# A change to a kernel

A Trainium2 kernel in raw Bass. Each change is traced through the code before it is run; then its result is given, and at the end why.

## The inputs

From the reference program:

~~~python
kernel_name = 'mk_xattn_ffn_d2_seqx_r8_80cbb8'
~~~

The reference program's inputs, by name, type and shape:

~~~text
x: float32 [32, 64, 256]
ctx_2048: float32 [32, 64, 256]
mask_BxS2_ik0: int32 [32, 64]
L0_xattn_Wq: float32 [256, 256]
L0_xattn_Wg: float32 [256, 256]
L0_xattn_bg: float32 [256]
L0_xattn_Wkv: float32 [512, 256]
L0_xattn_Wo: float32 [256, 256]
L0_ffn_gate_w: float32 [8, 256]
L0_ffn_w_gate: float32 [8, 128, 256]
L0_ffn_w_up: float32 [8, 128, 256]
L0_ffn_w_down: float32 [8, 256, 128]
L0_ffn_sh_gate: float32 [256, 256]
L0_ffn_sh_up: float32 [256, 256]
L0_ffn_sh_down: float32 [256, 256]
L0_ffn_se_gate_w: float32 [1, 256]
L1_xattn_Wq: float32 [256, 256]
L1_xattn_bq: float32 [256]
L1_xattn_Wk: float32 [256, 256]
L1_xattn_bk: float32 [256]
L1_xattn_Wv: float32 [256, 256]
L1_xattn_bv: float32 [256]
L1_xattn_Wo: float32 [256, 256]
L1_xattn_bo: float32 [256]
L1_xattn_ln_gamma: float32 [256]
L1_xattn_ln_beta: float32 [256]
L1_xattn_residual_scale: float32 []
L1_ffn_W0: float32 [1024, 256]
L1_ffn_bias0: float32 [1024]
L1_ffn_W1: float32 [256, 1024]
L1_ffn_bias1: float32 [256]
~~~

## The kernel

This version passes the check below. Parts that the changes do not touch are left out, as marked.

~~~python
from contextlib import ExitStack
import numpy as np
import concourse.bass as bass
from concourse import mybir
F32 = mybir.dt.float32
F32R = mybir.dt.float32r
F16 = mybir.dt.float16
I32 = mybir.dt.int32
U32 = mybir.dt.uint32
ALU = mybir.AluOpType
ACT = mybir.ActivationFunctionType
AXIS = mybir.AxisListType
# ... lines 13 to 15 left out
TILES = TOKENS // P
# ... lines 17 to 56 left out
FFN_USED = KC * W1_COLS + (EXPERTS + SH // P) * D
FFN_CHUNK = -(-FFN_USED // TILES // 2) * 2
FFN_COLS = FFN_CHUNK * TILES
# ... lines 60 to 64 left out
L1_CHUNK = L1_COLS // TILES
# ... lines 66 to 70 left out
X_T, X_Q, X_O, X_C, X_S = 0, 3, 4, 5, (6, 1)
X_K, X_V = (7, 2), (6, 1)
M_T, M_H, M_O = 5, (1, 2, 3, 6), 7
class Slot:
# ... lines 75 to 82 left out
    def is_at(self, at):
        return isinstance(self.at, int) and self.at == at
# ... lines 85 to 87 left out
def after(eng, sem, t, back=0, base=0, per=1, extra=0):
    if isinstance(t, int) and t - back < 0:
        if base:
            eng.wait_ge(sem, base)
        return
    eng.wait_ge(sem, t * per + (base + per * (1 - back) + extra))
def build(nc, A, out):
    xs_d = nc.dram_tensor("xs_rows", (XROWS, D), F32, kind="Internal").ap()
    ys_d = nc.dram_tensor("ys_rows", (BLOCKS * P, D), F32, kind="Internal").ap()
    with ExitStack() as ctx:
        def sb(name, shape, dt=F32):
            return ctx.enter_context(nc.sbuf_tensor(name, shape, dt))
        def sem(name):
            return ctx.enter_context(nc.semaphore(name))
        x = sb("x", [P, TILES, D])
        raw = sb("raw", [P, L0_COLS])
# ... lines 104 to 167 left out
                at += n
            assert at <= arena.shape[1], at
            return parts
        def ring(ap):
            return ap.rearrange("p (r n) -> p r n", r=2)
        xTh, xTl, aTh, aTl = map(ring, carve(ar, [512] * 4))
        cTh, cTl = carve(ar, [2048, 1536, 512, 512])[2:]
        cTh, cTl = ring(cTh), ring(cTl)
        (mX,) = map(ring, carve(ar, [1024]))
        (xn,) = map(ring, carve(af, [512]))
        _, ek, rk, eq, rq, kk, qq, thg, ag, vx, smat, az = carve(af, [512] * 9 + [2 * 2 * VC, 4 * 2 * VC, D])
        ek, rk, kk, thg, ag, vx = map(ring, (ek, rk, kk, thg, ag, vx))
        vx = [vx[:, r, :].rearrange("p (c n) -> p c n", c=2) for r in range(2)]
        smat = smat.rearrange("p (r b n) -> p r b n", r=2, b=2)
        xT2h, xT2l = (w[:, 0:KC * TOKENS].rearrange("p (c n) -> p c n", c=KC) for w in (w1h, w1l))
        xn2 = [rows_early[:, i, :] for i in range(6)] + [rows_late[:, i, :] for i in range(2)]
        route_sc = raw[:, 1476:1636].rearrange("p (t n) -> p t n", n=ROUTES)
        top_v = raw[:, 1636:1764].rearrange("p (t n) -> p t n", n=8)
        picks = raw[:, 1764:2020].rearrange("p (k t e) -> p k t e", k=2, e=EXPERTS)
        member = raw[:, 2020:2148].rearrange("p (t e) -> p t e", e=EXPERTS)
        place = raw[:, 2148:2276].rearrange("p (t e) -> p t e", e=EXPERTS)
        picked = raw[:, 2276:2532].rearrange("p (k t e) -> p k t e", k=2, e=EXPERTS)
        _, hid, _, cmp, zeros = carve(af, [512, 3 * 512, 3584, 896, D])
        hid = hid.rearrange("p (r n) -> p r n", r=3)
        cmp = cmp[:, 0:2 * BLOCKS * EXPERTS].rearrange("p (r b e) -> p r b e", r=2, e=EXPERTS)
        hTh, hTl = (w[:, 0:2048].rearrange("p (r m n) -> p r m n", r=2, m=2) for w in (w0h, w0l))
        _, gub, _, xb = carve(af, [512, 512, 1024, 2048])
        xb = xb.rearrange("p (r b n) -> p r b n", r=4, b=2)
        gub = gub.rearrange("p (r b n) -> p r b n", r=2, b=2)
        yb = ring(raw[:, 1024:2048])
        _, bxh, bxl, bhh, _, bhl = carve(ar, [1024, 1024, 1024, 512, 1024, 512])
        bxh, bxl, bhh, bhl = map(ring, (bxh, bxl, bhh, bhl))
        gy = [raw[:, r * 2 * D:(r + 1) * 2 * D].rearrange("p (k n) -> p k n", k=2) for r in range(2)]
        gy += [rows_early[:, 2 * r:2 * r + 2, :] for r in range(3)] + [rows_late[:, :, :]]
        _, pp, cn, _, dl = map(ring, carve(af, [1536, 2048, 512, 1344, 512]))
        dn = carve(af, [5952, 768])[1].rearrange("p (r n) -> p r n", r=3)
        assert 2 * FFN_CHUNK <= 964 and 2532 <= L0_COLS
        qb = raw[:, 1024:2048]
        qb = qb.rearrange("p (r c b j q) -> p r c b j q", r=2, c=KC, b=2, j=2)
        w0h_kept, w0l_kept, wfh0, wfh1, wfh2, wfl0, wfl1, wfl2 = kept
        NKB, NVB = 4 * 2 * P, 4 * PAIRS * PVC
        kb_at = [(wfh0, 0), (wfh0, NKB), (wfh2, 0), (wfh2, NKB), (wfh1, 0), (wfl0, 0), (wfl1, 0), (wfl2, 0)]
        vb_at = [(w0h_kept, 0), (w0h_kept, NVB), (w0l_kept, 0), (w0l_kept, NVB)] + [(w, NKB) for w, _ in kb_at[4:]]
        kb = [w[:, a:a + NKB].rearrange("p (r c b h k) -> p r c b h k", r=2, c=KC, b=2, h=2) for w, a in kb_at]
        vb_flat = [w[:, a:a + NVB] for w, a in vb_at]
        vb = [w.rearrange("p (r b g n) -> p r b g n", r=2, b=2, g=PAIRS) for w in vb_flat]
        ctx_pair = [ctx_raw[:, :, :], ring(af[:, 1024:1536])]
        cT_pair = [(cTh, cTl), (ring(ctx_odd[:, 0:512]), ring(ctx_odd[:, 512:1024])), (aTh, aTl)]
        pp = [pp[:, r, :].rearrange("p (b i n) -> p b i n", b=2, i=2) for r in range(2)]
        mx16 = raw[:, 2048:2304]
        md16, me16, mo = carve(af, [512, 2048, 256, 1024])[1:]
        mx16 = mx16.bitcast(F16).rearrange("p (r n) -> p r n", r=2)
        md16 = md16.bitcast(F16).rearrange("p (r n t) -> p r n t", r=2, n=NFF)
        me16 = me16.bitcast(F16).rearrange("p (k n) -> p k n", k=2)
        mo = mo.rearrange("p (r k n) -> p r k n", r=2, k=2)
        mX = [mX[:, r, :].rearrange("p (c t) -> p c t", c=KC) for r in range(2)]
        mD = [w[:, 0:NFF * 2 * P].rearrange("p (n t) -> p n t", n=NFF) for w in (w0h, w0l)]
        def wmat(h, l, at, k, n):
            return [w[:, at:at + k * n].rearrange("p (k n) -> p k n", k=k) for w in (h, l)]
        kvw, qw, gw, ow = (wmat(w0h, w0l, at, KC, n) for at, n in ((L0_KV, 512), (L0_Q, D), (L0_G, D), (L0_O, D)))
        downs = [w[2] for w in (wfh, wfl)]
        q1w, k1w, v1w, o1w = (wmat(w1h, w1l, at, KC, D) for at in (L1_Q, L1_K, L1_V, L1_O))
        m0w = wmat(w1h, w1l, L1_W0, KC, FF)
        m1w = wmat(w1h, w1l, L1_W1, NFF, D)
        x_in = [sem("x_ident_in"), sem("x_in_rest")]
        const_in, late_in = sem("const_x_in"), sem("late_in")
        w0_in = [sem(f"w0_in{i}") for i in range(5)]
        w0_hi, w0_lo = sem("w0_hi"), sem("w0_lo")
        ctx_in = [sem("ctx_in0"), sem("ctx_in1")]
        w_in = [sem("w_in0"), sem("w_in1")]
        setup_v, setup_p = sem("setup_vector"), sem("setup_pool")
        w_hi, w_lo = sem("weights_hi"), sem("weights_lo")
        ln_stat, ln_moment, ln_var, ln_rstd = sem("ln_stats"), sem("ln_moments"), sem("ln_var"), sem("ln_rstd")
        a_moments, a_shifted = sem("a_moments"), sem("a_shifted")
        xn_ready, xT_psum, xT_hi, xT_lo = sem("xn_ready"), sem("xT_psum"), sem("xT_hi"), sem("xT_lo")
        ctx_hi, ctx_lo = sem("ctx_hi"), sem("ctx_lo")
        x_done = [sem(f"x_done{i}") for i in range(3)]
        router_in = sem("router_weights_in")
        x_block_in = [sem(f"x_block_in{i}") for i in range(4)]
        y_stored = [sem(f"y_stored{i}") for i in range(2)]
        y_row_in = [sem(f"y_row_in{i}") for i in range(RING)]
        rows_scattered, tails_zeroed = [sem(f"rows_scattered{i}") for i in range(8)], sem("tails_zeroed")
        block = ctx.enter_context(nc.Block())
        def product(out_ap, left, right, first=True, last=True):
            (lh, ll), (rh, rl) = left, right
            nc.tensor.matmul(out_ap, lh, rh, start=first, stop=False)
            nc.tensor.matmul(out_ap, lh, rl, start=False, stop=False)
            return nc.tensor.matmul(out_ap, ll, rh, start=False, stop=last)
        def ln_stats(dve, t):
            dve.wait_ge(x_done[2], t + 1)
            if t < 2:
                dve.wait_ge(S2["x_moments"], 3 * TILES)
            else:
                dve.wait_ge(ln_var, t - 1)
            nc.vector.bn_stats(st[:, t % 2, :], x[:, t, :]).then_inc(ln_stat, 1)
        def ln_aggr(dve, t):
            dve.wait_ge(ln_stat, t + 1)
            nc.vector.bn_aggr(mv[:, t % 2, :], st[:, t % 2, :]).then_inc(ln_moment, 1)
        def ln_rstd_step(pool, t):
            r = t % 2
            pool.wait_ge(ln_moment, t + 1)
            nc.gpsimd.tensor_tensor(ve[:, r:r + 1], mv[:, r, 1:2], eps[:, 0:1], ALU.add).then_inc(ln_var, 1)
            pool.wait_ge(ln_var, t + 1)
            if t >= 2:
                pool.wait_ge(xn_ready, LN_BASE[3] + t - 1)
            nc.gpsimd.tensor_tensor(rstd[:, r:r + 1], ve[:, r:r + 1], mhalf[:, 0:1], ALU.pow).then_inc(ln_rstd, 1)
        def ln_norm(dve, t):
            r = t % 2
            dve.wait_ge(ln_rstd, t + 1)
            if t >= 2:
                dve.wait_ge(xT_psum, LN_BASE[3] + t - 1)
            nc.vector.tensor_scalar(mx16[:, r, :], x[:, t, :], mv[:, r, 0:1], rstd[:, r:r + 1],
                                    ALU.subtract, ALU.mult).then_inc(xn_ready, 1)
        def transpose_x(pe, stage, t, r, bank):
            base = LN_BASE[stage]
            after(pe, xn_ready, t, 0, base)
            after(pe, xT_lo, t, 1, base)
            for c in range(KC):
                last = nc.tensor.transpose(PS[:, bank, c * P:(c + 1) * P], xn[:, r, c * P:(c + 1) * P], ident[:, :])
            last.then_inc(xT_psum, 1)
        def xT_hi_step(act, stage, t, r, bank):
            base = LN_BASE[stage]
            after(act, xT_psum, t, 0, base)
            after(act, xT_lo, t, 2, base)
            nc.scalar.activation(xTh[:, :, r * P:(r + 1) * P], PS[:, bank, 0:D].rearrange("p (c t) -> p c t", c=KC),
                                 ACT.Copy).then_inc(xT_hi, 1)
        def xT_lo_step(dve, stage, t, r, bank):
            after(dve, xT_hi, t, 0, LN_BASE[stage])
            at = slice(r * P, (r + 1) * P)
            nc.vector.tensor_tensor(xTl[:, :, at], PS[:, bank, 0:D].rearrange("p (c t) -> p c t", c=KC),
                                    xTh[:, :, at].bitcast(F32), ALU.subtract).then_inc(xT_lo, 1)
        def xT(r, c):
            return [w[:, c, r * P:(r + 1) * P] for w in (xTh, xTl)]
# ... lines 301 to 308 left out
        def in_ring(eng, sems, t, r, before=0):
            eng.wait_ge(sems[r], t * 8 + (16 - 8 * r + 16 * before))
        def ctx_hi_step(act, t, r):
            in_ring(act, ctx_in, t, r)
            after(act, S0["kv_psum"], t, 2)
            after(act, ctx_lo, t, 2)
            nc.scalar.activation(cTh[:, :, r * P:(r + 1) * P], ctx_raw[:, r, :].rearrange("p (c t) -> p c t", c=KC),
                                 ACT.Copy).then_inc(ctx_hi, 1)
        def ctx_lo_step(pool, t, r):
            after(pool, ctx_hi, t)
            after(pool, S0["kv_psum"], t, 2)
# ... lines 320 to 332 left out
        def by_chunk(p):
            return ctx_pair[p % 2].rearrange("p r (c t) -> p c r t", c=KC)
        def ffn_pieces(t):
            at = t * FFN_CHUNK
            for part, (a, b) in enumerate(FFN_PARTS):
                first, last = max(a, at), min(b, at + FFN_CHUNK)
                if first < last:
                    yield part, slice(first - a, last - a), slice(first - at, last - at)
        def weights_hi_step(act, turn, t, r):
            in_ring(act, w_in, t, r, 8 * turn)
            if turn == 0:
                for part, to, at in ffn_pieces(t):
                    last = nc.scalar.activation(wfh[part][:, to], raw[:, r * FFN_CHUNK + at.start:r * FFN_CHUNK + at.stop],
                                                ACT.Copy)
            else:
                last = nc.scalar.activation(w1h[:, bass.ts(t, L1_CHUNK)], raw[:, r * FFN_CHUNK:r * FFN_CHUNK + L1_CHUNK],
                                            ACT.Copy)
            last.then_inc(w_hi, 1)
        def weights_lo_step(pool, turn, t, r):
            after(pool, w_hi, t, 0, TILES * turn)
            if turn == 0:
                for part, to, at in ffn_pieces(t):
                    last = nc.gpsimd.tensor_tensor(
                        wfl[part][:, to], raw[:, r * FFN_CHUNK + at.start:r * FFN_CHUNK + at.stop],
                        wfh[part][:, to].bitcast(F32), ALU.subtract)
            else:
                to = bass.ts(t, L1_CHUNK)
                last = nc.gpsimd.tensor_tensor(w1l[:, to], raw[:, r * FFN_CHUNK:r * FFN_CHUNK + L1_CHUNK],
                                               w1h[:, to].bitcast(F32), ALU.subtract)
            last.then_inc(w_lo, 1)
        S0 = {n: sem("s0_" + n) for n in (
            "kv_psum", "q_psum", "g_psum", "k_parts", "v_ready", "q_parts", "gate_tanh", "k_ready", "q_ready",
            "ktv_psum", "s_ready", "attn_psum", "den", "z", "az", "ag_ready", "agT_psum", "agT_hi", "agT_lo",
            "o_psum")}
        R = {n: sem("route_" + n) for n in (
            "setup", "weights_hi", "weights", "moments", "shift", "xn", "T", "hi", "lo", "psum", "scores", "top",
            "gap", "gap_e", "mix", "member", "carry", "rank_psum", "total_psum", "place", "table", "rows", "words", "tails", "first")}
        S1 = {n: sem("s1_" + n) for n in (
            "g_psum", "u_psum", "gate", "a", "h", "h_hi", "h_lo", "o_psum")}
        E = {n: sem("e_" + n) for n in (
            "T", "x_hi", "x_lo", "gu", "silu", "h", "hT", "h_hi", "h_lo", "y", "y_out")}
        x_shared = sem("x_shared")
        S2 = {n: sem("s2_" + n) for n in (
            "ctx_lo", "zeroed", "zeroed_dve", "q_psum", "k_psum", "v_psum", "q_ready", "kb_ready", "vb_ready", "scores_psum", "clipped", "probs", "pv_psum",
            "sums", "cn_ready", "cnT_psum", "cnT_hi", "cnT_lo", "o_psum", "delta", "x_moments", "d_moments",
            "shifted", "normed", "scaled", "beta")}
        S3 = {n: sem("s3_" + n) for n in (
            "x_ready", "h_psum", "gelu", "d_ready", "o_psum", "e16", "o_ready")}
        stored = [sem("stored0"), sem("stored1")]
        @block.sync
        def _(sp):
            def load(dst, src, s):
                sp.dma_start(dst, src).then_inc(s, 16)
            x_d = A["x"].rearrange("(t p) d -> p t d", p=P)
            load(x[:, 0:2, :], x_d[:, 0:2, :], x_in[0])
            load(ident[:, :], A["ident"], x_in[0])
            load(ctx_raw[:, 0, :], A["ctxT"][0], ctx_in[0])
            for i in range(4):
                load(raw[:, W0_AT[i]:W0_AT[i + 1]], A["w_l0"][:, W0_AT[i]:W0_AT[i + 1]], w0_in[i])
            load(bg_raw[:, :], A["bg"], const_in)
            load(x[:, 2:4, :], x_d[:, 2:4, :], const_in)
            load(blockmask[:, :], A["blockmask"], const_in)
            load(ctx_raw[:, 1, :], A["ctxT"][1], ctx_in[1])
            load(raw[:, W0_AT[4]:], A["w_l0"][:, W0_AT[4]:], w0_in[4])
# ... lines 397 to 418 stand in the diff
                    load_w(0, i * 2 + r, r)
            for r in range(2):
                load_w(0, TILES - 2 + r, r)
            sp.wait_ge(R["setup"], 2)
            load(xs_d[EXPERTS * REGION:, :].rearrange("(b p) d -> p b d", p=P),
                 zeros.unsqueeze(1).to_broadcast([P, TAIL, D]), tails_zeroed)
            def load_ctx_pair(p):
                if p == 0:
                    sp.wait_ge(ctx_lo, TILES)
                elif p == 1:
                    sp.wait_ge(S1["h_lo"], 2 * GROUPS_SH)
                else:
                    sp.wait_ge(*lo_done(p - 2))
                load(ctx_pair[p % 2], A["ctxT"][2 * p:2 * p + 2].rearrange("t p d -> p t d"), ctx_in[p % 2])
            load_ctx_pair(0)
            sp.wait_ge(R["tails"], 2)
            for e in range(EXPERTS):
                row = sp.value_load(tail_i[0:1, e:e + 1], min_val=0, max_val=XROWS - P)
                load(xs_d[bass.ds(row, P), :], zeros, tails_zeroed)
            sp.wait_ge(R["rows"], 1)
            places = {}
            def load_places(j):
                _, values = nc.values_load_multi_w_load_instructions(
                    row_i[0:1, 2 * j:2 * j + 2 * LOAD], engines=[mybir.EngineType.SP], min_val=0, max_val=XROWS - P,
                    skip_runtime_bounds_check_because="a block's row is a multiple of 128 under the number of rows")
                for k in range(LOAD):
                    places[j + k] = values[2 * k:2 * k + 2]
            def load_block(j):
                if j % LOAD == 0:
                    load_places(j)
                if j >= 4:
                    sp.wait_ge(E["T"], j - 3)
                for b, row in enumerate(places.pop(j)):
                    load(xb[:, j % 4, b, :], xs_d[bass.ds(row, P), :], x_block_in[j % 4])
            def store_block(j):
                sp.wait_ge(E["y_out"], j + 1)
                load(ys_d[2 * j * P:(2 * j + 2) * P, :].rearrange("(b p) d -> p b d", p=P),
                     yb[:, j % 2, :].rearrange("p (b d) -> p b d", b=2), y_stored[j % 2])
            sp.wait_ge(tails_zeroed, 16 * (EXPERTS + 1))
            for done in rows_scattered:
                sp.wait_ge(done, 16 * 2 * TILES // 8)
            for j in range(4):
                load_block(j)
            for t in range(2):
                load_w(1, t, t)
            for j in range(BPAIRS):
                if j + 4 < BPAIRS:
                    load_block(j + 4)
                if j >= 2:
                    store_block(j - 2)
                if 2 <= j - WEIGHTS_AT + 1 < TILES:
                    load_w(1, j - WEIGHTS_AT + 1, (j + 1) % 2)
                if j in LOAD_CTX_AT:
                    load_ctx_pair(LOAD_CTX_AT.index(j) + 1)
            for j in range(BPAIRS - 2, BPAIRS):
                store_block(j)
            for p in range(4, CPAIRS):
                load_ctx_pair(p)
            out_d = out.rearrange("(g k p) d -> g p k d", p=P, k=2)
            with sp.Fori(0, GROUPS // 2) as i:
                for r in range(2):
                    sp.wait_ge(S3["o_ready"], i * 2 + (r + 1))
                    load(out_d[i * 2 + r], mo[:, r, :, :], stored[r])
            for r in range(2):
                sp.wait_ge(stored[r], 16 * GROUPS // 2)
        @block.gpsimd
        def _(pool):
# ... lines 486 to 514 left out
            def slot0(s):
                if s.is_at(0):
# ... lines 517 to 563 left out
                    nc.gpsimd.indirect_dma_start(
                        out=gy[t % RING][:, k, :], out_offset=None, in_=ys_d,
                        in_offset=bass.IndirectOffsetOnAxis(posy[:, k, t:t + 1], 0)).then_inc(y_row_in[t % RING], 16)
            def joint_rstd(n):
                kinds = slice(0 if n < TILES else 1, 2 if n >= JOIN else 1)
                wide = kinds.stop - kinds.start
                at, before = n % TILES, shift_count(n - 1)
                if n < TILES:
                    pool.wait_ge(S2["x_moments"], 3 * n + 3)
                if n >= JOIN:
                    pool.wait_ge(S2["d_moments"], 2 * (n - JOIN) + 2)
                nc.gpsimd.tensor_tensor(vej[:, at, kinds], mvj[:, at, kinds, 1], eps[:, 0:wide],
                                        ALU.add).then_inc(S2["shifted"], 1)
                pool.wait_ge(S2["shifted"], before + 1)
                nc.gpsimd.tensor_tensor(rj[:, at, kinds], vej[:, at, kinds], mhalf[:, 0:wide],
                                        ALU.pow).then_inc(S2["shifted"], 1)
                pool.wait_ge(S2["shifted"], before + 2)
                for k in range(kinds.start, kinds.stop):
                    nc.gpsimd.tensor_scalar(sj[:, at, k:k + 1], mvj[:, at, k, 0:1], rj[:, at, k:k + 1], -1.0,
                                            ALU.mult, ALU.mult).then_inc(S2["shifted"], 1)
            def add_beta(t):
                pool.wait_ge(xn_ready, LN_BASE[2] + t + 1)
                nc.gpsimd.tensor_tensor(x[:, t, :], x[:, t, :], rows[:, 3, :], ALU.add).then_inc(S2["beta"], 1)
            def add_delta(t):
                pool.wait_ge(S2["beta"], t + 1)
                pool.wait_ge(S2["scaled"], t + 1)
                nc.gpsimd.tensor_tensor(x[:, t, :], x[:, t, :], dn[:, t % 3, :], ALU.add).then_inc(x_done[2], 1)
            pool.wait_ge(E["gu"], 2 * BPAIRS)
            values_setup(6, 4)
            ctx_pair_lo(2)
            pool.wait_ge(E["y"], BPAIRS)
            values_setup(7, 5)
            pool.wait_ge(w_lo, 2 * TILES)
            pool.wait_ge(R["first"], 6)
            for r in range(2):
                pool.wait_ge(y_stored[r], 16 * BPAIRS // 2)
            for t in range(3):
                gather(t)
            joint_rstd(0)
            gather(3)
            joint_rstd(1)
            gather(4)
            joint_rstd(2)
            gather(5)
            def slot2(s):
                if s.at + 3 < TILES + JOIN:
                    joint_rstd(s.at + 3)
                if TILES - 3 <= s.at < TILES + 1:
                    ln_rstd_step(pool, s.at - TILES + 3)
                if tile := s.tile(6):
                    gather(tile[0])
                if tile := s.tile(-1):
                    add_beta(tile[0])
                if tile := s.tile(-7):
                    add_delta(tile[0])
            each_slot(0, TILES + 4, slot2)
            for t in range(4, 6):
                ln_rstd_step(pool, t)
            for t in range(TILES - 2, TILES):
                add_delta(t)
            for t in range(6, TILES):
                ln_rstd_step(pool, t)
        @block.scalar
        def _(act):
            def split_hi(i):
                a, b = W0_AT[i:i + 2]
                act.wait_ge(w0_in[i], 16)
                nc.scalar.activation(w0h[:, a:b], raw[:, a:b], ACT.Copy).then_inc(w0_hi, 1)
            ctx_hi_step(act, 0, 0)
            split_hi(0)
            xT_hi_step(act, 0, 0, 0, B_T)
            split_hi(1)
            xT_hi_step(act, 0, 1, 1, B_T)
            split_hi(2)
            split_hi(3)
            ctx_hi_step(act, 1, 1)
            split_hi(4)
            def route_norm(u):
                act.wait_ge(R["shift"], 3 * u + 3)
                if u >= 8:
                    act.wait_ge(R["T"], u - 7)
                    act.wait_ge(rows_scattered[u % 8], 32)
                nc.scalar.activation(xn2[u % 8], x[:, u, :], ACT.Identity, bias=r_shift[:, u:u + 1],
                                     scale=r_rstd[:, u:u + 1]).then_inc(R["xn"], 1)
            def route_hi(u):
                act.wait_ge(R["T"], u + 1)
                nc.scalar.activation(xT2h[:, :, u * P:(u + 1) * P],
                                     PS[:, B_T, D:2 * D].rearrange("p (c t) -> p c t", c=KC),
                                     ACT.Copy).then_inc(R["hi"], 1)
            def norm(t):
                act.wait_ge(a_shifted, 4 * (t // 2) + 4)
                act.wait_ge(xT_psum, t - 1)
                nc.scalar.activation(xn[:, t % 2, :], x[:, t, :], ACT.Identity, bias=a_shift[:, t:t + 1],
                                     scale=a_rstd[:, t:t + 1]).then_inc(xn_ready, 1)
            def attended_hi(t):
                act.wait_ge(S0["agT_psum"], t + 1)
                if t >= 2:
                    act.wait_ge(S0["o_psum"], t - 1)
                    act.wait_ge(S0["agT_lo"], t - 1)
                nc.scalar.activation(aTh[:, t % 2, :], PS[:, B_TA, 0:D], ACT.Copy).then_inc(S0["agT_hi"], 1)
            def slot0(s):
                if s.at >= 1 and (tile := s.tile(1)):
                    if s.at >= 5:
                        act.wait_ge(R["T"], s.at - 4)
                    after(act, S0["g_psum"], tile[0], 2)
                    xT_hi_step(act, 0, *tile, B_T)
                if tile := s.tile(-5):
                    route_hi(tile[0])
                if tile := s.tile(-2):
                    attended_hi(tile[0])
                if tile := s.tile(0):
                    t, r = tile
                    after(act, S0["kv_psum"], t)
                    after(act, S0["k_ready"], t, 2)
                    nc.scalar.activation(ek[:, r, :], PS[:, B_KV, 0:D], ACT.Exp)
                    nc.scalar.activation(rk[:, r, :], PS[:, B_KV, 0:D], ACT.Relu).then_inc(S0["k_parts"], 1)
                    after(act, S0["ktv_psum"], t, 2)
# ... lines 681 to 687 stand in the diff
                    norm(tile[0])
                    ctx_hi_step(act, *tile)
                if s.ring == 0 and s.tile(0):
                    after(act, S0["q_psum"], s.pair)
                    after(act, S0["q_ready"], s.pair, 1)
                    nc.scalar.activation(eq, PS[:, B_Q, :], ACT.Exp)
                    nc.scalar.activation(rq, PS[:, B_Q, :], ACT.Relu).then_inc(S0["q_parts"], 1)
                if s.is_at(0):
                    ctx_hi_step(act, 2, 0)
                    norm(2)
                if tile := s.tile(0):
                    t, r = tile
                    after(act, S0["g_psum"], t)
                    after(act, S0["ag_ready"], t, 2)
                    nc.scalar.activation(thg[:, r, :], PS[:, B_GO, 0:D], ACT.Tanh,
                                         scale=0.5).then_inc(S0["gate_tanh"], 1)
                if tile := s.tile(-3):
                    route_norm(tile[0])
                if tile := s.tile(0):
                    weights_hi_step(act, 0, *tile)
            each_slot(0, TILES - 1, slot0)
            def shared_tanh(q):
                act.wait_ge(S1["g_psum"], q + 1)
                if q < 3:
                    act.wait_ge(S0["k_ready"], TILES)
                    act.wait_ge(S0["q_ready"], TILES // 2)
                else:
                    act.wait_ge(S1["h_lo"], q - 2)
                if q < SILU_FROM:
                    nc.scalar.activation(hid[:, q % 3, :], PS[:, H_G[q % 2], :], ACT.Tanh, scale=0.5).then_inc(S1["gate"], 1)
                else:
                    nc.scalar.activation(hid[:, q % 3, :], PS[:, H_G[q % 2], :], ACT.Silu).then_inc(S1["gate"], 1)
            def shared_hi(q):
                g, m = divmod(q, 2)
                act.wait_ge(S1["h"], q + 1)
                if g >= 2:
                    act.wait_ge(S1["o_psum"], 4 * (g - 1))
                nc.scalar.activation(hTh[:, g % 2, m, :], hid[:, q % 3, :], ACT.Copy).then_inc(S1["h_hi"], 1)
            attended_hi(TILES - 2)
            route_hi(TILES - 5)
            route_norm(TILES - 3)
            shared_tanh(0)
            route_hi(TILES - 4)
            attended_hi(TILES - 1)
            route_norm(TILES - 2)
            shared_hi(0)
            shared_tanh(1)
            route_hi(TILES - 3)
            route_norm(TILES - 1)
            shared_hi(1)
            shared_tanh(2)
            route_hi(TILES - 2)
            route_hi(TILES - 1)
            shared_hi(2)
            shared_tanh(3)
            act.wait_ge(R["gap"], 2)
            nc.scalar.activation(gap_e[:, :, :], gaps[:, :, :], ACT.Exp).then_inc(R["gap_e"], 1)
            shared_hi(3)
            for q in range(4, 2 * GROUPS_SH):
                shared_tanh(q)
                shared_hi(q)
            def block_x_hi(j):
                act.wait_ge(E["T"], j + 1)
                if j >= 2:
# ... lines 752 to 857 left out
            def halves_up(g):
# ... lines 859 to 861 left out
                for k in range(2):
                    src = PS[:, M_T if g else X_Q, k * P:(k + 1) * P].bitcast(F16).rearrange("p (c t) -> p c t", c=KC)
                    nc.scalar.activation(mX[g % 2][:, :, k * P:(k + 1) * P], src, ACT.Copy).then_inc(S3["x_ready"], 1)
# ... lines 865 to 886 left out
            def slot2(s):
# ... lines 888 to 897 left out
                if s.is_at(TILES - 1):
# ... lines 899 to 901 left out
                if s.is_at(TILES):
# ... lines 903 to 905 left out
                if s.is_at(TILES + 1):
# ... lines 907 to 914 left out
        def _(dve):
# ... lines 916 to 918 left out
            def split_w0(i):
                a, b = W0_AT[i:i + 2]
                dve.wait_ge(w0_hi, i + 1)
                nc.vector.tensor_tensor(w0l[:, a:b], raw[:, a:b], w0h[:, a:b].bitcast(F32),
                                        ALU.subtract).then_inc(w0_lo, 1)
# ... lines 924 to 956 left out
            dve.wait_ge(x_in[0], 32)
# ... lines 958 to 969 left out
            dve.wait_ge(const_in, 16 * 3)
# ... lines 971 to 1029 left out
                nc.vector.tensor_copy(posi[:, :, tiles], posf[:, :, tiles]).then_inc(done, 1)
            def attended(t):
                r = t % 2
                at = PS[:, B_A, 0:2 * VC].rearrange("p (c n) -> p c n", c=2)
                den, hz = (tiny[:, r, a:a + HEADS].rearrange("p (c h) -> p c h", c=2) for a in (0, HEADS))
                dve.wait_ge(S0["attn_psum"], t + 1)
                nc.vector.tensor_scalar(den, at[:, :, P:VC], 1e-6, 2.0, ALU.add, ALU.mult).then_inc(S0["den"], 1)
                dve.wait_ge(S0["den"], t + 1)
                nc.vector.reciprocal(hz, den).then_inc(S0["z"], 1)
                dve.wait_ge(S0["z"], t + 1)
                nc.vector.tensor_tensor(
                    az.rearrange("p (c h e) -> p c h e", c=2, h=HPC),
                    at[:, :, 0:P].rearrange("p c (h e) -> p c h e", h=HPC),
                    hz.unsqueeze(3).to_broadcast([P, 2, HPC, HD]), ALU.mult).then_inc(S0["az"], 1)
                dve.wait_ge(S0["az"], t + 1)
                dve.wait_ge(S0["gate_tanh"], t + 1)
                if t >= 2:
                    dve.wait_ge(S0["agT_psum"], t - 1)
                nc.vector.scalar_tensor_tensor(out=ag[:, r, :], in0=thg[:, r, :], scalar=1.0, in1=az,
                                               op0=ALU.add, op1=ALU.mult).then_inc(S0["ag_ready"], 1)
            def add_attended(t):
                dve.wait_ge(S0["o_psum"], t + 1)
                nc.vector.tensor_tensor(x[:, t, :], PS[:, B_GO, D:2 * D], x[:, t, :], ALU.add).then_inc(x_done[0], 1)
            def attended_lo(t):
                dve.wait_ge(S0["agT_hi"], t + 1)
                if t >= 2:
                    dve.wait_ge(S0["o_psum"], t - 1)
                nc.vector.tensor_tensor(aTl[:, t % 2, :], PS[:, B_TA, 0:D], aTh[:, t % 2, :].bitcast(F32),
                                        ALU.subtract).then_inc(S0["agT_lo"], 1)
            def slot0(s):
                if s.at >= 1 and (tile := s.tile(1)):
                    if s.at >= 5:
                        dve.wait_ge(R["hi"], s.at - 4)
                    xT_lo_step(dve, 0, *tile, B_T)
                if tile := s.tile(-5):
                    route_lo(tile[0])
                if tile := s.tile(-2):
                    attended_lo(tile[0])
                if tile := s.tile(0):
                    t, r = tile
                    after(dve, S0["k_parts"], t)
                    after(dve, S0["ktv_psum"], t, 2)
                    nc.vector.scalar_tensor_tensor(out=kk[:, r, :], in0=ek[:, r, :], scalar=1.0, in1=rk[:, r, :],
                                                   op0=ALU.min, op1=ALU.add).then_inc(S0["k_ready"], 1)
                if tile := s.tile(-1):
                    attended(tile[0])
                if s.ring == 0 and s.tile(0):
                    after(dve, S0["q_parts"], s.pair)
                    after(dve, S0["attn_psum"], s.at, 1)
                    nc.vector.scalar_tensor_tensor(out=qq, in0=eq, scalar=1.0, in1=rq,
                                                   op0=ALU.min, op1=ALU.add).then_inc(S0["q_ready"], 1)
                if tile := s.tile(0):
                    t, r = tile
                    after(dve, S0["ktv_psum"], t)
                    after(dve, S0["attn_psum"], t, 2)
                    for b in range(2):
                        last = nc.vector.tensor_tensor(smat[:, r, b, :], PS[:, B_S + b, 0:2 * VC], blockmask[:, :],
                                                       ALU.mult)
                    last.then_inc(S0["s_ready"], 1)
                if tile := s.tile(-5):
                    route_scores(tile[0])
                if s.at % PER_BATCH == 1 and s.tile(-2 * PER_BATCH - 1):
                    places(s.at // PER_BATCH - 2)
                if tile := s.tile(-2):
# ... lines 1094 to 1099 stand in the diff
                if tile := s.tile(-5):
# ... lines 1101 to 1107 stand in the diff
                dve.wait_ge(S1["gate"], q + 1)
                nc.vector.scalar_tensor_tensor(out=hid[:, q % 3, :], in0=hid[:, q % 3, :], scalar=1.0,
                                               in1=PS[:, H_G[q % 2], :], op0=ALU.add, op1=ALU.mult).then_inc(S1["a"], 1)
            def hidden(q):
                dve.wait_ge(S1["u_psum"], q + 1)
                if q < SILU_FROM:
                    dve.wait_ge(S1["a"], q + 1)
                    nc.vector.tensor_tensor(hid[:, q % 3, :], hid[:, q % 3, :], PS[:, H_U[q % 2], :],
                                            ALU.mult).then_inc(S1["h"], 1)
                else:
                    dve.wait_ge(S1["gate"], q + 1)
                    nc.vector.scalar_tensor_tensor(out=hid[:, q % 3, :], in0=hid[:, q % 3, :], scalar=2.0,
                                                   in1=PS[:, H_U[q % 2], :], op0=ALU.mult,
                                                   op1=ALU.mult).then_inc(S1["h"], 1)
            def hidden_lo(q):
                g, m = divmod(q, 2)
                dve.wait_ge(S1["h_hi"], q + 1)
                nc.vector.tensor_tensor(hTl[:, g % 2, m, :], hid[:, q % 3, :], hTh[:, g % 2, m, :].bitcast(F32),
                                        ALU.subtract).then_inc(S1["h_lo"], 1)
            def add_shared(t):
                dve.wait_ge(S1["o_psum"], t + 1)
                if t == TILES - 1:
                    dve.wait_ge(R["xn"], TILES)
                dve.wait_ge(R["mix"], 2)
                nc.vector.scalar_tensor_tensor(out=x[:, t, :], in0=PS[:, H_O[t % 4], 0:D], scalar=mix[:, 1, t:t + 1],
                                               in1=x[:, t, :], op0=ALU.mult, op1=ALU.add).then_inc(x_shared, 1)
            totals = PS[:, B_TA, TOTAL_AT:TOTAL_AT + EXPERTS]
            def gap_step():
                nc.vector.tensor_tensor(gaps[:, 0, :], top_v[:, :, 1], top_v[:, :, 0], ALU.subtract).then_inc(R["gap"], 1)
                nc.vector.tensor_scalar(gaps[:, 1, :], route_sc[:, :, EXPERTS], -1.0, None, ALU.mult).then_inc(R["gap"], 1)
            def mixing():
                dve.wait_ge(R["gap_e"], 1)
                nc.vector.tensor_scalar(mix_d[:, :, :], gap_e[:, :, :], 2.0, 2.0, ALU.mult, ALU.add).then_inc(R["mix"], 1)
                dve.wait_ge(R["mix"], 1)
                nc.vector.reciprocal(mix[:, :, :], mix_d[:, :, :]).then_inc(R["mix"], 1)
                dve.wait_ge(R["mix"], 2)
                nc.vector.tensor_tensor(mix2[:, :], mix[:, 0, :], gap_e[:, 0, :], ALU.mult).then_inc(R["mix"], 1)
            def tails():
                dve.wait_ge(R["total_psum"], 1)
                nc.vector.scalar_tensor_tensor(out=tail_f[:, :], in0=iota8[:, :], scalar=float(REGION), in1=totals,
                                               op0=ALU.mult, op1=ALU.add).then_inc(R["tails"], 1)
                nc.vector.tensor_scalar(e_blocks[:, :], totals, 1.0 / P, None, ALU.mult).then_inc(R["table"], 1)
                dve.wait_ge(R["tails"], 1)
                nc.vector.tensor_copy(tail_i[:, :], tail_f[:, :]).then_inc(R["tails"], 1)
            def block_table():
                over = cmp[:, 0, 0:TILES, :].rearrange("p t e -> p (t e)").rearrange("p (e t) -> p e t", e=EXPERTS)
                upto, past, skipped = cmp[:, 1, 0:EXPERTS, :], cmp[:, 0, :, :], cmp[:, 1, :, :]
                done = R["table"]
                dve.wait_ge(done, 1)
                nc.vector.tensor_tensor(over, wide(e_blocks, 2, TILES), wide(step[:, 0:TILES], 1, EXPERTS),
                                        ALU.is_gt).then_inc(done, 1)
                dve.wait_ge(done, 2)
                nc.vector.tensor_reduce(e_blk[:, :], over, AXIS.X, ALU.add).then_inc(done, 1)
                dve.wait_ge(done, 3)
                nc.vector.tensor_tensor(upto, upto8[:, :, :], wide(e_blk, 1, EXPERTS), ALU.mult).then_inc(done, 1)
                dve.wait_ge(done, 4)
                nc.vector.tensor_reduce(e_end[:, :], upto, AXIS.X, ALU.add).then_inc(done, 1)
                dve.wait_ge(done, 5)
                nc.vector.tensor_tensor(e_first[:, :], e_end[:, :], e_blk[:, :], ALU.subtract).then_inc(R["first"], 1)
                nc.vector.tensor_tensor(past, wide(step[:, 0:BLOCKS], 2, EXPERTS), wide(e_end, 1, BLOCKS),
                                        ALU.is_ge).then_inc(done, 1)
                dve.wait_ge(done, 6)
                nc.vector.tensor_reduce(b_exp[:, :], past, AXIS.X, ALU.add).then_inc(done, 1)
# ... lines 1171 to 1447 left out
            def slot2(s):
# ... lines 1449 to 1465 left out
                if s.is_at(TILES):
# ... lines 1467 to 1479 left out
                if s.is_at(TILES):
# ... lines 1481 to 1500 left out
        def _(pe):
# ... lines 1502 to 1506 left out
            pe.wait_ge(x_in[0], 32)
# ... lines 1508 to 1577 left out
            def slot0(s):
                if tile := s.tile(0):
                    t, r = tile
                    after(pe, ctx_lo, t)
                    after(pe, ctx_hi, t)
                    if s.is_at(0):
                        keep_busy(WARM[1])
                    after(pe, S0["v_ready"], t, 1)
                    for c in range(KC):
                        if s.is_at(0):
                            pe.wait_ge(w0_lo, c + 1)
# ... lines 1589 to 1592 left out
                if s.ring == 0 and s.tile(0):
                    after(pe, xT_lo, s.at, -1)
                    after(pe, S0["q_parts"], s.pair, 1)
                    if s.is_at(0):
                        pe.wait_ge(w0_lo, 3)
# ... lines 1598 to 1603 left out
                if tile := s.tile(0):
                    t, r = tile
                    after(pe, xT_lo, t)
                    after(pe, S0["gate_tanh"], t, 1)
                    after(pe, x_done[0], t, 3)
                    if s.is_at(0):
                        pe.wait_ge(w0_lo, 4)
# ... lines 1611 to 1617 left out
                if tile := s.tile(0):
                    t, r = tile
                    after(pe, S0["k_ready"], t)
                    after(pe, S0["v_ready"], t)
                    after(pe, S0["s_ready"], t, 1)
# ... lines 1623 to 1671 left out
            pe.wait_ge(w_lo, TILES)
# ... lines 1673 to 1753 left out
            def keys(p):
                pe.wait_ge(*lo_done(p))
                if p == 0:
                    pe.wait_ge(w_lo, TILES + 4)
# ... lines 1758 to 1815 left out
            pe.wait_ge(w_lo, 2 * TILES)
# ... lines 1817 to 1918 left out
            def slot2(s):
                if tile := s.tile(0):
                    scores(tile[0])
                if s.is_at(0):
# ... lines 1923 to 1925 left out
                if s.is_at(TILES):
# ... lines 1927 to 1934 left out
                if s.is_at(TILES + 2):
# ... lines 1936 to 1938 left out
                if s.is_at(TILES - 2):
                    pe.wait_ge(setup_v, 8)
                    halves_T(0)
                if s.is_at(TILES + 1):
# ... lines 1943 to 1953 left out
def laid_out(i):
# ... lines 1955 to 1965 left out
    a["w_ffn"] = ffn.reshape(P, TILES, FFN_CHUNK).transpose(1, 0, 2)
    l1 = np.concatenate([by_contraction(i[n]) for n in ("L1_xattn_Wq", "L1_xattn_Wk", "L1_xattn_Wv", "L1_xattn_Wo",
                                                        "L1_ffn_W0", "L1_ffn_W1")], 1)
    a["w_l1"] = l1.reshape(P, TILES, L1_CHUNK).transpose(1, 0, 2)
# ... lines 1970 to 1995 left out
~~~

## The check

Each version is built for the chip and then run in the instruction-level simulator with its race detector on. The run must end, and the outputs must be finite and agree with the reference within bounds. A version can fail by a data race, a semaphore race, a deadlock, NaN or inf, wrong values, a read of memory that it has not written, or a refusal by the build. The simulator fills memory that was never written with NaN and refuses most reads of bytes that still belong to an earlier tile. The race detector takes semaphore waits and drains, with what follows from them, as order. Queue order serves between TensorE's matmuls and transposes, except in the row-tile case below; on another engine it does not order a compute instruction's write after an earlier compute instruction's read, whatever the distance. It also counts as data races, when nothing orders them, two engines on one PSUM bank and 32-partition quadrant, reads included; two matmuls from different row tiles of one tiling mode into one bank and quadrant; and two Pool instructions in which different Q7 cores both read or both write the same 16 partitions, the cores being counted from each operand's start partition. A wait on an engine's compute instruction covers its earlier compute instructions. Most reads of SBUF or PSUM bytes last written under another tensor's name are refused, padding included.

## Change 1, to the kernel above

~~~diff
--- before.py
+++ after.py
@@ -397,22 +397,23 @@
             def load_ctx(t, r):
                 after(sp, ctx_lo, t, 2)
                 load(ctx_raw[:, r, :], A["ctxT"][t], ctx_in[r])
+            def load_w(turn, t, r):
+                src, n = ((A["w_ffn"], FFN_CHUNK), (A["w_l1"], L1_CHUNK))[turn]
+                after(sp, w_lo, t, 2, TILES * turn)
+                load(raw[:, r * FFN_CHUNK:r * FFN_CHUNK + n], src[t], w_in[r])
             load_ctx(2, 0)
-            load(x[:, 4:TILES, :], x_d[:, 4:TILES, :], x_in[1])
+            load(x[:, 4:6, :], x_d[:, 4:6, :], const_in)
             load_ctx(3, 1)
+            sp.wait_ge(w0_lo, 5)
+            load_w(0, 0, 0)
+            load(x[:, 6:TILES, :], x_d[:, 6:TILES, :], x_in[1])
+            load_w(0, 1, 1)
             for c in range(KC):
                 t, at = divmod(c * W1_COLS + ROUTER_AT, FFN_CHUNK)
                 load(rw_raw[:, c, :], A["w_ffn"][t][:, at:at + ROUTES], router_in)
             for dst, name in ((headmask, "headmask"), (iota8, "iota8"), (cols, "cols"), (rs, "rs"), (mask_i, "mask")):
                 load(dst[:, :], A[name], late_in)
             load(rows[:, :, :], A["rows"], late_in)
-            def load_w(turn, t, r):
-                src, n = ((A["w_ffn"], FFN_CHUNK), (A["w_l1"], L1_CHUNK))[turn]
-                after(sp, w_lo, t, 2, TILES * turn)
-                load(raw[:, r * FFN_CHUNK:r * FFN_CHUNK + n], src[t], w_in[r])
-            sp.wait_ge(w0_lo, 5)
-            for t in range(2):
-                load_w(0, t, t)
             with sp.Fori(1, TILES // 2 - 1) as i:
                 for r in range(2):
                     load_ctx(i * 2 + (2 + r), r)
@@ -681,7 +682,7 @@
                     act.wait_ge(setup_p, 4)
                     nc.scalar.activation(vx[r][:, :, 0:P], PS[:, B_KV, D:2 * D].rearrange("p (c n) -> p c n", c=2),
                                          ACT.Copy).then_inc(S0["v_ready"], 1)
-                if s.is_at(1):
+                if s.is_at(3):
                     act.wait_ge(router_in, 16 * KC)
                     nc.scalar.activation(rwh, rw_raw[:, :, :], ACT.Copy).then_inc(R["weights_hi"], 1)
                 if (tile := s.tile(2)) and s.at:
@@ -1094,6 +1095,8 @@
                     add_attended(tile[0])
                     route_stats(tile[0])
                 if s.is_at(0):
+                    dve.wait_ge(const_in, 16 * 4)
+                if s.is_at(2):
                     dve.wait_ge(x_in[1], 16)
                 if tile := s.tile(4):
                     moments(tile[0])
@@ -1101,7 +1104,7 @@
                     route_top(tile[0])
                 if s.at % PER_BATCH == 0 and s.tile(-2 * PER_BATCH):
                     choose(s.at // PER_BATCH - 2)
-                if s.is_at(2):
+                if s.is_at(3):
                     setup_late()
             each_slot(0, TILES - 1, slot0)
             def gate_factor(q):
~~~

### Trace

1. The diff, hunk by hunk.
 - SP: `load_w` is defined earlier. The load `x[:, 4:TILES]` on `x_in[1]` becomes `x[:, 4:6]` on `const_in` plus `x[:, 6:TILES]` on `x_in[1]`. `sp.wait_ge(w0_lo, 5)` and the two first `load_w` calls into `raw` move ahead of the router and late loads.
 - ACT: the cast of `rw_raw` into `rwh` moves from slot 1 to slot 3.
 - DVE: slot 0 now waits `const_in` for 64, and slot 2 waits `x_in[1]` for 16.
 - DVE: `setup_late()` moves from slot 2 to slot 3.

2. Can the moved SP wait stall the queue for good? `w0_lo` reaches 5 through five `split_w0` steps, each after `w0_hi`. ACT issues `split_hi(0)` to `split_hi(4)` before its slots. These need `w0_in[0..4]`, whose five loads precede the moved wait on SP. `ctx_hi_step(act, 1, 1)`, before `split_hi(4)`, needs `ctx_in[1]`, also loaded earlier. The printed chain is free of a cycle. The DVE call sites of `split_w0` are left out.

3. Does `raw` get overwritten too early? `load_w(0, 0, 0)` and `load_w(0, 1, 1)` stay after `w0_lo >= 5`. For t = 0 and 1, back = 2 and base = 0, so `after` adds no wait. DVE's split is the last printed reader of the first weights and follows ACT's read through `w0_hi`. The order that protected these bytes remains.

4. Do the x tiles arrive before use? DVE calls `moments(tile[0])` with `s.tile(4)`: tile 4 in slot 0, tile 5 in slot 1, tile 6 in slot 2. Slot 0 waits `const_in >= 64`, which is all four transfers of 16, so tiles 4 and 5 are covered. Slot 2 waits `x_in[1] >= 16` before tile 6. This split fits, and the last tiles are under the same `x_in[1]` transfer.

5. Do the delayed router steps close a cycle? ACT's cast in slot 3 follows its K parts and V copy. DVE's `setup_late` stands at the end of slot 3, after work that already needs ACT's slot 3. Route scores start at offset -5, so they come later. `router_in` still waits 16 * KC and its loads sit before the steady SP loop. The Pool consumer of `weights_hi`, if any, is among the left-out lines; nothing printed turns the delay into a deadlock.

6. What does the older `const_in` wait now mean? SP puts three transfers on it: `bg_raw`, `x[:, 2:4, :]`, `blockmask`. The DVE prologue has `dve.wait_ge(const_in, 16 * 3)`. Before the change 48 was the whole total, so it named exactly those three. Afterwards the total is 64, and 48 is an intermediate value.

7. Is the fourth transfer held until that DVE wait has passed? Before it, SP runs `load_ctx(2, 0)`, where `after(sp, ctx_lo, 2, 2)` gives 2 + (1 - 2) = 1, hence `ctx_lo >= 1`. That value comes from Pool's `ctx_lo_step` for tile 0, which waits on `ctx_hi`; ACT's first step makes that from `ctx_in[0]`. `after` on `kv_psum` at t = 0 adds nothing. No printed link runs from DVE's 48-wait to this Pool step. The later `w0_lo >= 5` stands after the new load and cannot help it.

8. Can the fourth load then contribute? The Trainium skill's DMA page states that completion is not first-in-first-out per issuing engine, and that two transfers in flight on one semaphore can satisfy a wait before the earlier one landed. Take `bg_raw` 16, `x[:, 4:6]` 16 and `x[:, 2:4]` 16: the count is 48 while `blockmask` is outstanding. Engine-wise partial counts mix likewise. So different increments can meet the wait, and the bytes it guarded are not assured.

9. Does the later 64-wait repair this? It is in slot 0 and covers all four only from there. The prologue wait has already been met ambiguously, and any prologue read of `x[:, 2:4]` lies between them.

10. Weighing: the buffer moves, tile split and delayed router cast close on the printed lines. The ambiguous `const_in >= 48` is met first, in the DVE prologue, and its unordered increment is present on any schedule. Data reads behind it would be secondary. The forecast is a semaphore race; the remaining doubt is the left-out Pool prologue, which could order `ctx_lo` after the wait.

Verdict before the run: it fails with a semaphore race (chance of passing: 17 in 100).

### Result

The version failed with a semaphore race.

~~~text
SemaphoreRace: DVE (I-2990) waits for semaphore $102 const_x_in >= 48, which can be met by SP (I-70) (incremented it to 16), SP (I-71) (incremented it to 32), SP (I-72) (incremented it to 48) and also by SP (I-71) (incremented it to 32), SP (I-72) (incremented it to 48), SP (I-77) (incremented it to 64): on hardware the wait may pass after either.
~~~

## Trying a fix

Steps 6 to 8 found it: DVE I-2990 is the `const_in` wait for 48. SP I-70, I-71 and I-72 reach it, but so do I-71, I-72 and I-77, the added `x[:, 4:6, :]` load. An SP wait for 48 must order I-77 after the three counted transfers.

~~~diff
--- before.py
+++ after.py
@@ -403,4 +403,5 @@
                 load(raw[:, r * FFN_CHUNK:r * FFN_CHUNK + n], src[t], w_in[r])
             load_ctx(2, 0)
+            sp.wait_ge(const_in, 16 * 3)
             load(x[:, 4:6, :], x_d[:, 4:6, :], const_in)
             load_ctx(3, 1)
~~~

Only I-70, I-71 and I-72 can bring SP's wait to 48, and the fourth increment then follows all three, which makes it safe for DVE's wait in the prologue. SP waits for its own earlier transfers, so no cycle arises, and no semaphore is added. The slot 0 wait for 64 still covers all four. The remaining risk is a second fault behind the first one, most likely a left-out Pool or PE step that needs the router cast before slot 3. Chance of passing: 77 in 100.

The patched version passed the check.

The run confirms that SP's wait for 48 cures the semaphore race, and that no second fault shows in this check; the patched version was not run on a chip. All four hunks of the change stay. Given up is an overlap: the `x[:, 4:6, :]` load, and every SP step behind it, such as `load_ctx(3, 1)`, now waits until the three earlier transfers have landed. No hunk was tested alone.

## Why change 1 failed

Before the change, 48 was the total of `const_in`, so DVE's `dve.wait_ge(const_in, 16 * 3)` could be met in only one way. The deciding rule is that an increment which a wait did not count is safe when it is ordered after that wait, or after the increments that the wait counted; the fourth load was ordered after neither. The patch supplies the second order. On a chip, DVE could pass while one of the three is still in flight, and what it then reads could be stale (not run).

The trace in hindsight. The forecast was right, and steps 6 to 8 decided it. The result settles the doubt of step 10, whether the left-out Pool prologue orders `ctx_lo` after the wait: it does not. Step 7 asks only for an order after the DVE wait; an order after the three counted transfers is enough too, and the patch uses it. Step 2 rested partly on the unprinted call sites of `split_w0`, step 5 on an unprinted consumer of `weights_hi`; the patched version keeps both moves and passes, so neither deadlocks.

To carry over. When a DMA is added to a semaphore that others already use, recheck every existing wait on it: a wait that was the full total becomes ambiguous unless the new DMA is issued only after that wait has passed, or after the transfers that it counts have landed.
